# A change to a kernel

A Trainium2 kernel in raw Bass. Each change is traced through the code before it is run; then its result is given, and at the end why.

## The inputs

The reference program's inputs, by name, type and shape:

~~~text
x: float32 [32, 112, 512]
ctx_2048: float32 [32, 375, 512]
mask_Bx1xSxS2_ff0: float32 [32, 1, 112, 375]
L0_xattn_Wq: float32 [512, 512]
L0_xattn_bq: float32 [512]
L0_xattn_Wk: float32 [512, 128]
L0_xattn_bk: float32 [128]
L0_xattn_Wv: float32 [512, 128]
L0_xattn_bv: float32 [128]
L0_xattn_Wo: float32 [512, 512]
L0_xattn_bo: float32 [512]
L0_xattn_gamma: float32 [512]
L0_xattn_beta: float32 [512]
L1_xattn_Wq: float32 [512, 512]
L1_xattn_bq: float32 [512]
L1_xattn_Wk: float32 [512, 128]
L1_xattn_bk: float32 [128]
L1_xattn_Wv: float32 [512, 128]
L1_xattn_bv: float32 [128]
L1_xattn_Wo: float32 [512, 512]
L1_xattn_bo: float32 [512]
L1_xattn_gamma: float32 [512]
L1_xattn_beta: float32 [512]
~~~

## The kernel

This version passes the check below. Parts that the changes do not touch are left out, as marked.

~~~python
import concourse.bass as bass
from concourse import mybir
from contextlib import ExitStack
F32 = mybir.dt.float32
BF16 = mybir.dt.bfloat16
U32 = mybir.dt.uint32
I32 = mybir.dt.int32
ALU = mybir.AluOpType
ACT = mybir.ActivationFunctionType
AX_X = mybir.AxisListType.X
B, S, S2, D = 32, 112, 375, 512
NH, NKV, HD = 32, 8, 16
NG = NH // NKV
LAYERS = 2
PAR = 2
P = 128
DC = D // P
KC = 3
KCS = S2 // KC
GL = NG * S
SCALE = float(HD) ** -0.5
EPS = 1e-6
LOWEST = -3.0e38
UNITS = LAYERS * B // PAR
PER = B // PAR
TERMS = [(0, 0), (0, 1), (1, 0), (1, 1), (0, 2), (2, 0)]
NT = len(TERMS)
KT = NT * HD
PARTS = 3
KM = KT + PARTS
MLOADS = 4
MROW = B * S * S2 // (MLOADS * KCS)
BLOADS = 4
BROW = B * S * S2 // (BLOADS * P)
assert MROW * MLOADS * KCS == B * S * S2 == BROW * BLOADS * P
PIECES = 12
HALF = PIECES // 2
PAIRS = NH // 2
PAIRS_AT = [2, 1, 2, 2, 0, 1, 1, 1, 2, 2, 1, 1]
PAIR0 = [sum(PAIRS_AT[:k]) for k in range(PIECES + 1)]
HH = NH // 2
NSTACK = 2 * NT
assert KCS * KC == S2 and PAIR0[-1] == PAIRS and KM <= P and PAIR0[7] >= PAIRS // 2
def units(p, i):
    main = i
    ahead = i + p
    post = i - 1 + p
    proj = i + 1
    stored = i - 1
    return main, ahead, post, proj, stored
def exists(p, i):
    return tuple(0 <= n < UNITS for n in units(p, i))
def layers(p, i):
    return tuple(0 if n < PER else 1 for n in units(p, i))
def starts_layer(p, i):
    return isinstance(i, int) and (p, i) == (0, PER - 1)
def need(eng, sem, value):
    if isinstance(value, int) and value <= 0:
        return
    eng.wait_ge(sem, value)
def piece(k):
    half, chunk, pair = k // HALF, (k % HALF) // 2, k % 2
    return chunk, [4 * half + 2 * pair + j for j in range(2)]
def cross_attention_two_layers(nc, xT_d, x_d, ctxT_d, mask_d, mflat_d, W, out):
    y_d = nc.dram_tensor("y_mid", (B, S, D), F32, kind="Internal").ap()
    yT_d = nc.dram_tensor("yT_mid", (B, P, DC * S), F32, kind="Internal").ap()
    mbits_d = mflat_d.rearrange("n p m -> (n p m)").rearrange("(n p m) -> n p m", n=BLOADS, p=P)
    with ExitStack() as ctx:
        def sb(name, shape, dt=F32):
            return ctx.enter_context(nc.sbuf_tensor(name, shape, dt))
        def ps(name, shape, dt=F32):
            return ctx.enter_context(nc.psum_tensor(name, shape, dt))
        def sem(name):
            return ctx.enter_context(nc.semaphore(name))
        def two(make, name, *a):
            return [make(f"{name}{n}", *a) for n in range(2)]
        wq = two(sb, "wq", [P, DC, NG, P])
        wk = two(sb, "wk", [P, DC, P])
# ... lines 79 to 82 left out
        bk = two(sb, "bk", [P, 1])
# ... lines 84 to 87 left out
        ident = sb("ident", [P, P])
        ident4 = sb("ident4", [S, NG, S])
        negident = sb("negident", [S, S], BF16)
# ... lines 91 to 95 left out
        mcol = sb("mcol", [P, 1])
        mrow = sb("mrow", [1, 2])
        mflag = sb("mflag", [1, 1], I32)
        ctxT = two(sb, "ctxT", [P, DC, S2])
        xT = two(sb, "xT", [P, DC, S])
        xin = two(sb, "xin", [S, D])
        mask = two(sb, "mask", [S, S2])
        qf = sb("qf", [P, GL])
        qr = sb("qr", [P, GL])
        qp = sb("qp", [P, PARTS, GL], BF16)
        kf = sb("kf", [P, S2])
        kr = sb("kr", [P, S2])
        kp = two(sb, "kp", [P, PARTS, S2], BF16)
        qs = two(sb, "qs", [P, NKV, GL], BF16)
        ks = two(sb, "ks", [P, NKV, S2], BF16)
        vs = two(sb, "vs", [KCS, KC, NKV, HD, 2])
        scratch = sb("scratch", [S, 2, S2])
        mx = two(sb, "mx", [S, NH])
        mr = sb("mr", [S, HH])
        mp = sb("mp", [S, PARTS, HH], BF16)
        mT = sb("mT", [PARTS * HH, S], BF16)
        probs = sb("probs", [P, PIECES, 2, GL])
        mbits = probs[:, :, :, :].rearrange("p a b c -> p (a b c)").bitcast(U32)
        oraw = [sb(f"oraw{h}", [P, GL]) for h in range(2)]
        oc = sb("oc", [P, GL])
        osum = sb("osum", [P, GL])
        orec = sb("orec", [P, GL])
        on = sb("on", [P, GL])
        res = sb("res", [S, D])
        tsum = sb("tsum", [S, D])
# ... lines 126 to 131 left out
        yT = sb("yT", [P, DC, S])
        sc = ps("sc", [P, 2, 512])
        ms = [ps(f"ms{h}", [P, 2, 512]) for h in range(2)]
        pv = ps("pv", [P, 512])
        job = ps("job", [P, 512])
# ... lines 137 to 141 left out
        ids = sem("ids")
        idd = sem("idd")
        warm_set = sem("warm_set")
        flag_col = sem("flag_col")
        flag_row = sem("flag_row")
        flag_ok = sem("flag_ok")
# ... lines 148 to 155 left out
        t_ps = two(sem, "t_ps")
        mt_ps = two(sem, "mt_ps")
        k_evac = two(sem, "k_evac")
# ... lines 159 to 168 left out
        yT_ready = two(sem, "yT_ready")
# ... lines 170 to 179 left out
        pv_evac = [two(sem, f"pv_evac{p}") for p in range(2)]
# ... lines 181 to 191 left out
        yT_out = two(sem, "yT_out")
        NK, NQ, NW = 2, 2, (6, 10)
        block = ctx.enter_context(nc.Block())
        @block.sync
        def _(sp):
            def count(value):
                return value if isinstance(value, int) else sp.snap(value)
            def batch(p, n, layer):
                return count(2 * n + p - B * layer)
            def load_ctx(p, n, layer):
                b, before = batch(p, n, layer), count(n)
                need(sp, v_ps[p], before)
                need(sp, k_ps[p], before)
                sp.dma_start(ctxT[p][:, :, :].rearrange("p a b -> p (a b)"), ctxT_d[b]).then_inc(ctx_in[p], 16)
            def load_mask(p, n, layer):
                b, before = batch(p, n, layer), count(PIECES * n)
                need(sp, sc_ps[p], before)
                sp.dma_start(mask[p][:, :], mask_d[b]).then_inc(mask_in[p], 16)
            def load_xT(p, n, layer):
                b, before = batch(p, n, layer), count(n)
                turned = count(16 * (n - PER) + 16) if layer == 1 else 0
                need(sp, q_ps[p], before)
                need(sp, yT_out[p], turned)
                src = xT_d if layer == 0 else yT_d
                sp.dma_start(xT[p][:, :, :].rearrange("p a b -> p (a b)"), src[b]).then_inc(xT_in[p], 16)
            def load_x(p, n, layer):
                b, before, half = batch(p, n, layer), count(n), count(PIECES * n + HALF)
                stored = count(16 * (n - PER) + 16) if layer == 1 else 0
                sp.wait_ge(sc_ps[p], half)
                need(sp, res_ready[p], before)
                need(sp, y_out[p], stored)
                src = x_d if layer == 0 else y_d
                sp.dma_start(xin[p][:, :], src[b]).then_inc(x_in[p], 16)
            def store_y(p, n, layer):
                b, made = batch(p, n, layer), count(n + 1)
                sp.wait_ge(y_ready[p], made)
                dst = y_d if layer == 0 else out
                sp.dma_start(dst[b], y[p][:, :]).then_inc(y_out[p], 16)
            def store_yT(p, n):
                b, made = batch(p, n, 0), count(n + 1)
                sp.wait_ge(yT_ready[p], made)
                sp.dma_start(yT_d[b], yT[:, :, :].rearrange("p a b -> p (a b)")).then_inc(yT_out[p], 16)
            def stack_terms(p, h, dst, src, which, of=range(PARTS)):
                for t, parts in enumerate(TERMS):
                    if parts[which] not in of:
                        continue
                    sp.dma_start(dst[HD * t:HD * t + HD, 4 * h:4 * h + 4, :].rearrange("d g n -> d (g n)"),
                                 src[64 * h:64 * h + 64, parts[which], :]).then_inc(stack[p][h], 16)
            def max_rows(p, h, value):
                sp.wait_ge(mt_evac[p], value)
                sp.dma_start(qs[p][KT:KM, 4 * h:4 * h + 4, :].rearrange("p g n -> p (g n)"), mT[:, :])\
                  .then_inc(m_rows[p][h], 16)
            def outputs(p, h, value):
                sp.wait_ge(pv_evac[p][h], value)
                sp.dma_start(osum[64 * h:64 * h + 64, :], oraw[h][1::2, :]).then_inc(sum_in[p], 16)
                sp.dma_start(oc[64 * h:64 * h + 64, :], oraw[h][0::2, :]).then_inc(o_in[p], 16)
            def slot(p, i, has, lay):
                main, ahead, post, proj, stored = units(p, i)
                m_ok, a_ok, p_ok, j_ok, s_ok = has
# ... lines 251 to 298 left out
            def load_rows(L):
                for dst, key in ((bv, "bv"), (bo, "bo"), (gamma, "gamma"), (beta, "beta")):
                    n = dst[L].shape[0]
                    sp.dma_start(dst[L][:, :], W[L][key].to_broadcast([n, dst[L].shape[1]])).then_inc(w_in[L], 16)
            def load_wk(L, landed):
                sp.dma_start(wk[L][:, :, :].rearrange("p a b -> p (a b)"), W[L]["Wk"]).then_inc(landed, 16)
                sp.dma_start(bk[L][:, :], W[L]["bk"]).then_inc(landed, 16)
            def load_wq(L, landed):
                sp.dma_start(wq[L][:, :, :, :].rearrange("p a b c -> p (a b c)"), W[L]["Wq"]).then_inc(landed, 16)
                sp.dma_start(bq[L][:, :], W[L]["bq"]).then_inc(landed, 16)
            def load_wvo(L):
                sp.dma_start(wv[L][:, :, :].rearrange("p a b -> p (a b)"), W[L]["Wv"]).then_inc(w_in[L], 16)
                sp.dma_start(wo[L][:, :, :].rearrange("p a b -> p (a b)"), W[L]["Wo"]).then_inc(w_in[L], 16)
# ... lines 312 to 323 left out
            for p in range(PAR):
                sp.wait_ge(y_out[p], 16 * UNITS)
        @block.gpsimd
        def _(pool):
            nc.gpsimd.memset(ident[:, :], 0.0).then_inc(ids, 1)
            nc.gpsimd.memset(ident4[:, :, :], 0.0).then_inc(ids, 1)
            nc.gpsimd.memset(negident[:, :], 0.0).then_inc(ids, 1)
            nc.gpsimd.memset(zero[:, :], 0.0).then_inc(ids, 1)
            nc.gpsimd.memset(neghalf[:, :], -0.5).then_inc(ids, 1)
            pool.wait_ge(ids, 5)
            nc.gpsimd.affine_select(out=ident[:, :], in_=ident[:, :], compare_op=ALU.not_equal, fill=1.0,
                                    base=0, pattern=[[-1, P]], channel_multiplier=1).then_inc(idd, 1)
            nc.gpsimd.affine_select(out=ident4[:, :, :], in_=ident4[:, :, :], compare_op=ALU.not_equal, fill=1.0,
                                    base=0, pattern=[[0, NG], [-1, S]], channel_multiplier=1).then_inc(idd, 1)
            nc.gpsimd.affine_select(out=negident[:, :], in_=negident[:, :], compare_op=ALU.not_equal, fill=-1.0,
                                    base=0, pattern=[[-1, S]], channel_multiplier=1).then_inc(idd, 1)
            def slot(p, i, has, lay):
                main, ahead, post, proj, stored = units(p, i)
                m_ok, a_ok, p_ok, j_ok, s_ok = has
                o = 1 - p
                if starts_layer(p, i):
                    pool.wait_ge(w_in[1], 16 * NW[1])
                def max_parts(u, h, n, before):
                    cols = mx[u][:, HH * h:HH * h + HH]
                    done = 4 * (2 * n + h)
                    pool.wait_ge(max_done[u], PAIRS * n + PAIRS // 2 * (h + 1))
                    if before is not None:
                        pool.wait_ge(mt_ps[before[0]], before[1])
                    nc.gpsimd.tensor_tensor(mp[:, 0, :], cols, zero[:, :].to_broadcast([S, HH]), ALU.add).then_inc(m_part[u], 1)
                    pool.wait_ge(m_part[u], done + 1)
                    nc.gpsimd.tensor_tensor(mr[:, :], cols, mp[:, 0, :], ALU.subtract).then_inc(m_part[u], 1)
                    pool.wait_ge(m_part[u], done + 2)
                    nc.gpsimd.tensor_tensor(mp[:, 1, :], mr[:, :], zero[:, :].to_broadcast([S, HH]), ALU.add).then_inc(m_part[u], 1)
                    pool.wait_ge(m_part[u], done + 3)
                    nc.gpsimd.tensor_tensor(mp[:, 2, :], mr[:, :], mp[:, 1, :], ALU.subtract)\
                      .then_inc(m_part[u], 1)
                def weighted(h):
                    cols = slice(GL // 2 * h, GL // 2 * (h + 1))
                    if h == 0:
                        pool.wait_ge(o_in[o], 32 * (post + 1))
                    pool.wait_ge(o_rec[o], 4 * post + 2 * h + 2)
                    nc.gpsimd.tensor_tensor(on[:, cols], oc[:, cols], orec[:, cols], ALU.mult).then_inc(on_ready[o], 1)
                if m_ok:
                    max_parts(p, 1, main, (p, 2 * main + 1))
                if s_ok:
                    pool.wait_ge(ln[p], 3 * (stored + 1))
                    nc.gpsimd.tensor_tensor(rstd[:, :], veps[:, :], neghalf[:, :], ALU.pow).then_inc(rs_ready[p], 1)
                if p_ok:
                    pool.wait_ge(x_in[o], 16 * (post + 1))
                    if s_ok:
                        pool.wait_ge(o_evac[p], stored + 1)
                    nc.gpsimd.tensor_tensor(res[:, :], xin[o][:, :], bo[lay[2]][:, :], ALU.add).then_inc(res_ready[o], 1)
                if j_ok:
                    pool.wait_ge(k_p1[p], proj + 1)
                    nc.gpsimd.tensor_tensor(kr[:, :], kf[:, :], kp[p][:, 0, :], ALU.subtract).then_inc(k_r[p], 1)
                    pool.wait_ge(k_p2[p], proj + 1)
                    nc.gpsimd.tensor_tensor(kp[p][:, 2, :], kr[:, :], kp[p][:, 1, :], ALU.subtract).then_inc(k_p3[p], 1)
                if p_ok:
                    weighted(0)
                if a_ok:
                    max_parts(o, 0, ahead, (p, 2 * main + 2) if m_ok else None)
                if j_ok:
                    for h in range(2):
                        cols = slice(GL // 2 * h, GL // 2 * (h + 1))
                        pool.wait_ge(q_p1[p], 2 * proj + h + 1)
                        nc.gpsimd.tensor_tensor(qr[:, cols], qf[:, cols], qp[:, 0, cols], ALU.subtract)\
                          .then_inc(q_r[p], 1)
                if p_ok:
                    weighted(1)
                if j_ok:
                    for h in range(2):
                        cols = slice(GL // 2 * h, GL // 2 * (h + 1))
                        pool.wait_ge(q_p2[p], 2 * proj + h + 1)
                        nc.gpsimd.tensor_tensor(qp[:, 2, cols], qr[:, cols], qp[:, 1, cols], ALU.subtract)\
                          .then_inc(q_p3[p], 1)
            pool.wait_ge(w_in[0], 16 * NW[0])
            run(pool, slot)
        @block.scalar
        def _(act):
            def slot(p, i, has, lay):
# ... lines 404 to 406 left out
                if starts_layer(p, i):
                    act.wait_ge(w_in[1], 16 * NW[1])
                    act.wait_ge(consts, 3)
                def exp(k):
                    if not m_ok:
                        return
                    act.wait_ge(sc_ps[p], PIECES * main + k + 1)
                    if k == 0 and p_ok:
                        act.wait_ge(pv_ps[o], 2 * post + 1)
                    if k == HALF and p_ok:
                        act.wait_ge(pv_ps[o], 2 * post + 2)
                    nc.scalar.activation(probs[0:KCS, k, :, :], sc[0:KCS, :, 0:GL], ACT.Exp)\
                      .then_inc(exp_done[p], 1)
                def pv_out(u, h, n, before):
                    act.wait_ge(pv_ps[u], 2 * n + h + 1)
                    if before is not None:
                        need(act, sum_in[1 - u], 32 * before)
                        need(act, o_in[1 - u], 32 * before)
                    nc.scalar.copy(oraw[h][:, :], pv[:, 0:GL]).then_inc(pv_evac[u][h], 1)
                def m_out(u, h, n, before):
                    act.wait_ge(mt_ps[u], 2 * n + h + 1)
                    if before is not None:
                        need(act, m_rows[before[0]][1 - h], 16 * before[1])
                    nc.scalar.copy(mT[:, :], job[0:PARTS * HH, 0:S]).then_inc(mt_evac[u], 1)
                for k in range(PIECES):
                    exp(k)
                    if k == 0 and p_ok:
                        pv_out(o, 1, post, post + o)
                    if k == 4 and j_ok:
                        act.wait_ge(k_ps[p], proj + 1)
                        if a_ok:
                            act.wait_ge(k_r[o], ahead + 1)
                        if m_ok:
                            act.wait_ge(stack[p][0], 16 * NSTACK * (main + 1))
                            act.wait_ge(stack[p][1], 16 * NSTACK * (main + 1))
                        nc.scalar.activation(kf[:, :], job[:, 0:S2], ACT.Identity, bias=bk[lay[3]][:, 0:1])\
                          .then_inc(k_evac[p], 1)
                        act.wait_ge(k_evac[p], proj + 1)
                        nc.scalar.copy(kp[p][:, 0, :], kf[:, :]).then_inc(k_p1[p], 1)
                    if k == 3 and m_ok:
                        m_out(p, 1, main, (p, main + 1))
                    if k == 5 and j_ok:
                        act.wait_ge(k_r[p], proj + 1)
                        nc.scalar.copy(kp[p][:, 1, :], kr[:, :]).then_inc(k_p2[p], 1)
                    if k == 6 and j_ok:
                        act.wait_ge(q_ps[p], proj + 1)
                        if a_ok:
                            act.wait_ge(q_r[o], 2 * (ahead + 1))
                            act.wait_ge(stack[o][0], 16 * NSTACK * (ahead + 1))
                            act.wait_ge(stack[o][1], 16 * NSTACK * (ahead + 1))
                        for c in range(NG):
                            nc.scalar.activation(qf[:, S * c:S * c + S], job[:, S * c:S * c + S], ACT.Identity,
                                                 bias=bqs[lay[3]][:, c:c + 1], scale=SCALE).then_inc(q_evac[p], 1)
                        for h in range(2):
                            cols = slice(GL // 2 * h, GL // 2 * (h + 1))
                            act.wait_ge(q_evac[p], NG * proj + 2 * h + 2)
                            nc.scalar.copy(qp[:, 0, cols], qf[:, cols]).then_inc(q_p1[p], 1)
                    if k == 7 and m_ok:
                        pv_out(p, 0, main, main + p if p_ok else None)
                    if k == 7 and s_ok and lay[4] == 0:
                        act.wait_ge(t_ps[p], stored + 1)
                        if not isinstance(stored, int) or 2 * stored + p > 0:
                            need(act, yT_out[o], 16 * (stored + p))
                        nc.scalar.copy(yT[:, :, :].rearrange("p a b -> p (a b)"), job[:, 0:GL])\
                          .then_inc(yT_ready[p], 1)
                    if k == 8 and a_ok:
                        m_out(o, 0, ahead, (p, main + 1) if m_ok else None)
                    if k == 8 and j_ok:
                        for h in range(2):
                            cols = slice(GL // 2 * h, GL // 2 * (h + 1))
                            act.wait_ge(q_r[p], 2 * proj + h + 1)
                            nc.scalar.copy(qp[:, 1, cols], qr[:, cols]).then_inc(q_p2[p], 1)
            act.wait_ge(warm_set, 1)
            nc.scalar.activation(warm[:, :], warm[:, :], ACT.Exp)
            act.wait_ge(w_k, 16 * NK)
            act.wait_ge(consts, 2)
            run(act, slot)
        @block.vector
        def _(dve):
            nc.vector.memset(warm[:, :], 0.0).then_inc(warm_set, 1)
            for p in range(PAR):
                nc.vector.memset(qs[p][:, :, :].bitcast(U32), 0)
                nc.vector.memset(ks[p][:, :, :], 1.0)
                last = nc.vector.memset(vs[p][:, :, :, :, 1], 1.0)
            last.then_inc(consts, 1)
            dve.wait_ge(w_q, 16 * NQ)
            nc.vector.tensor_scalar(bqs[0][:, :], bq[0][:, :], SCALE, None, ALU.mult).then_inc(consts, 1)
            for n in range(BLOADS):
                dve.wait_ge(mf_in[n], 16)
                nc.vector.tensor_reduce(mcols[:, n:n + 1], mbits[:, BROW * n:BROW * (n + 1)], AX_X, ALU.max).then_inc(flag_col, 1)
            dve.wait_ge(flag_col, BLOADS)
            nc.vector.tensor_reduce(mcol[:, :], mcols[:, :], AX_X, ALU.max).then_inc(flag_col, 1)
            dve.wait_ge(flag_row, 1)
            nc.vector.tensor_reduce(mrow[:, 0:1], pv[0:1, 0:P], AX_X, ALU.max).then_inc(flag_ok, 1)
            dve.wait_ge(flag_ok, 1)
            nc.vector.tensor_scalar(mflag[:, :], mrow[:, 0:1], 0.0, None, ALU.is_gt).then_inc(flag_ok, 1)
            dve.wait_ge(w_in[0], 16 * NW[0])
            def slots(masked):
                def slot(p, i, has, lay):
                    main, ahead, post, proj, stored = units(p, i)
                    m_ok, a_ok, p_ok, j_ok, s_ok = has
                    o = 1 - p
                    if starts_layer(p, i + 1):
                        dve.wait_ge(w_in[1], 16 * NW[1])
                        nc.vector.tensor_scalar(bqs[1][:, :], bq[1][:, :], SCALE, None, ALU.mult).then_inc(consts, 1)
                    def maximum(j):
                        dve.wait_ge(ms_ps[o], PAIRS * ahead + j + 1)
                        if masked:
                            nc.vector.tensor_tensor(scratch[:, :, :], ms[j % 2][0:S, :, 0:S2],
                                                    mask[o][:, :].unsqueeze(1).to_broadcast([S, 2, S2]), ALU.add)\
                              .then_inc(m_masked[o], 1)
                            dve.wait_ge(m_masked[o], PAIRS * ahead + j + 1)
                            nc.vector.tensor_reduce(mx[o][:, 2 * j:2 * j + 2], scratch[:, :, :], AX_X, ALU.max)\
                              .then_inc(max_done[o], 1)
                            dve.wait_ge(max_done[o], PAIRS * ahead + j + 1)
                        else:
                            nc.vector.tensor_reduce(mx[o][:, 2 * j:2 * j + 2], ms[j % 2][0:S, :, 0:S2], AX_X, ALU.max)\
                              .then_inc(max_done[o], 1)
                    def values():
                        dve.wait_ge(v_ps[o], ahead + 1)
                        if p_ok:
                            dve.wait_ge(pv_ps[o], 2 * (post + 1))
                        nc.vector.tensor_tensor(
                            vs[o][:, :, :, :, 0], job[0:KCS, 0:KC * P].rearrange("p (c g d) -> p c g d", c=KC, d=HD),
                            bv[lay[1]][:, :].rearrange("p (g d) -> p g d", d=HD).unsqueeze(1)
                            .to_broadcast([KCS, KC, NKV, HD]), ALU.add).then_inc(v_ready[o], 1)
                    def reciprocal(n):
                        if n == 0:
                            dve.wait_ge(sum_in[o], 32 * (post + 1))
                        nc.vector.reciprocal(orec[:, S * n:S * n + S], osum[:, S * n:S * n + S])\
                          .then_inc(o_rec[o], 1)
                    def residual():
                        dve.wait_ge(o_ps[p], stored + 1)
                        dve.wait_ge(res_ready[p], stored + 1)
                        nc.vector.tensor_tensor(tsum[:, :], job[0:S, 0:D], res[:, :], ALU.add)\
                          .then_inc(o_evac[p], 1)
                    def statistics():
                        dve.wait_ge(o_evac[p], stored + 1)
                        nc.vector.bn_stats(stats[:, :], tsum[:, :]).then_inc(ln[p], 1)
                    def deviation():
                        dve.wait_ge(ln[p], 3 * stored + 1)
                        nc.vector.memset(pause[:, :], 0.0)
                        nc.vector.bn_aggr(mv[:, :], stats[:, :]).then_inc(ln[p], 1)
                        dve.wait_ge(ln[p], 3 * stored + 2)
                        nc.vector.tensor_scalar(veps[:, :], mv[:, 1:2], EPS, None, ALU.add).then_inc(ln[p], 1)
                    def centred():
                        nc.vector.scalar_tensor_tensor(out=zg[:, :], in0=tsum[:, :], scalar=mv[:, 0:1], in1=gamma[lay[4]][:, :],
                                                       op0=ALU.subtract, op1=ALU.mult).then_inc(zg_ready[p], 1)
                    def result_rows():
                        dve.wait_ge(rs_ready[p], stored + 1)
                        dve.wait_ge(zg_ready[p], stored + 1)
                        need(dve, y_out[p], 16 * stored)
                        if not isinstance(stored, int) or 0 < stored <= PER:
                            need(dve, t_ps[p], stored if lay[4] == 0 else PER)
                        nc.vector.scalar_tensor_tensor(out=y[p][:, :], in0=zg[:, :], scalar=rstd[:, 0:1], in1=beta[lay[4]][:, :],
                                                       op0=ALU.mult, op1=ALU.add).then_inc(y_ready[p], 1)
                    for k in range(PIECES):
                        if k == 0 and a_ok and masked:
                            dve.wait_ge(mask_in[o], 16 * (ahead + 1))
                        if k == 7 and a_ok and not masked:
                            dve.wait_ge(mask_in[o], 16 * (ahead + 1))
                        for step in range(max(PAIRS_AT[k], 1)):
                            if a_ok and step < PAIRS_AT[k]:
                                maximum(PAIR0[k] + step)
                            if k == 0 and step == 0 and s_ok:
                                residual()
                            if k == 1 and s_ok:
                                statistics()
                                deviation()
                            if k == 2 and step == 0 and a_ok:
                                values()
                            if k == 2 and step == 1 and s_ok:
                                centred()
                            if k == 3 and step == 0 and s_ok:
                                result_rows()
                            if k == 4 and p_ok:
                                reciprocal(0)
                            if k == 5 and p_ok:
                                reciprocal(1)
                            if k == 6 and p_ok:
                                reciprocal(2)
                            if k == 7 and p_ok:
                                reciprocal(3)
                return slot
            dve.wait_ge(flag_ok, 2)
            any_mask = dve.value_load(mflag[0:1, 0:1], min_val=0, max_val=1)
            with dve.If(any_mask == 0):
# ... lines 594 to 597 left out
        def _(pe):
            def slots(masked):
                def slot(p, i, has, lay):
# ... lines 601 to 603 left out
                    if starts_layer(p, i):
                        pe.wait_ge(w_in[1], 16 * NW[1])
                    job_free = [(o_evac[p], stored + 1) if s_ok else (mt_evac[p], 2 * main + 1) if m_ok else None]
                    def take_job_bank():
                        if job_free[0] is not None:
                            pe.wait_ge(*job_free[0])
                    def scores(k):
                        chunk, groups = piece(k)
                        if k == 0 or k == HALF:
                            pe.wait_ge(m_rows[p][k // HALF], 16 * (main + 1))
                        if k > 0:
                            pe.wait_ge(exp_done[p], PIECES * main + k)
                        elif p_ok:
                            pe.wait_ge(exp_done[o], PIECES * (post + 1))
                        rows = slice(KCS * chunk, KCS * chunk + KCS)
                        for j, g in enumerate(groups):
                            last = nc.tensor.matmul(sc[0:KCS, j, 0:GL], ks[p][0:KM, g, rows], qs[p][0:KM, g, :],
                                                    start=True, stop=not masked)
                            if masked:
                                last = nc.tensor.matmul(sc[0:KCS, j, 0:GL], mask[p][:, rows],
                                                        ident4[:, :, :].rearrange("p c l -> p (c l)"),
                                                        start=False, stop=True)
                        last.then_inc(sc_ps[p], 1)
                    def maximum(j):
                        if j % (PAIRS // 2) == 0:
                            pe.wait_ge(stack[o][2 * j // PAIRS], 16 * NSTACK * (ahead + 1))
                        if j >= 2:
                            pe.wait_ge(max_done[o], PAIRS * ahead + j - 1)
                        elif m_ok:
                            pe.wait_ge(max_done[p], PAIRS * main + PAIRS - 1 + j)
                        for n in range(2):
                            g, c = (2 * j + n) // NG, (2 * j + n) % NG
                            last = nc.tensor.matmul(ms[j % 2][0:S, n, 0:S2], qs[o][0:KT, g, S * c:S * c + S], ks[o][0:KT, g, :],
                                                    start=True, stop=True)
                        last.then_inc(ms_ps[o], 1)
                    def values(u, h, n, before):
                        if h == 0:
                            pe.wait_ge(v_ready[u], n + 1)
                        if before is not None:
                            need(pe, pv_evac[before[0]][1 - h], before[1])
                        for chunk in range(KC):
                            pe.wait_ge(exp_done[u], PIECES * n + HALF * h + 2 * chunk + 2)
                            for j in range(4):
                                last = nc.tensor.matmul(pv[32 * j:32 * j + 32, 0:GL],
                                                        vs[u][:, chunk, 4 * h + j, :, :].rearrange("s d two -> s (d two)"),
                                                        probs[0:KCS, HALF * h + 2 * chunk + j // 2, j % 2, :],
                                                        start=(chunk == 0), stop=(chunk == KC - 1))
                        last.then_inc(pv_ps[u], 1)
                    def max_columns(u, h, n):
                        take_job_bank()
                        pe.wait_ge(m_part[u], 4 * (2 * n + h + 1))
                        nc.tensor.matmul(job[0:PARTS * HH, 0:S], mp[:, :, :].rearrange("p a b -> p (a b)"), negident[:, :],
                                         start=True, stop=True).then_inc(mt_ps[u], 1)
                        job_free[0] = (mt_evac[u], 2 * n + h + 1)
                    def project_values(chunks):
                        if 0 in chunks:
                            take_job_bank()
                        for c in chunks:
                            for t in range(DC):
                                last = nc.tensor.matmul(job[0:KCS, P * c:P * c + P], ctxT[o][:, t, KCS * c:KCS * c + KCS],
                                                        wv[lay[1]][:, t, :], start=(t == 0), stop=(t == DC - 1))
                        if KC - 1 in chunks:
                            last.then_inc(v_ps[o], 1)
                            job_free[0] = (v_ready[o], ahead + 1)
                    def project_keys(chunks):
                        if 0 in chunks:
                            take_job_bank()
                            pe.wait_ge(ctx_in[p], 16 * (proj + 1))
                        for t in chunks:
                            last = nc.tensor.matmul(job[:, 0:S2], wk[lay[3]][:, t, :], ctxT[p][:, t, :],
                                                    start=(t == 0), stop=(t == DC - 1))
                        if DC - 1 in chunks:
                            last.then_inc(k_ps[p], 1)
                            job_free[0] = (k_evac[p], proj + 1)
                    def project_outputs(heads):
                        if 0 in heads:
                            take_job_bank()
                            pe.wait_ge(on_ready[o], 2 * post + 1)
                        if 2 in heads:
                            pe.wait_ge(on_ready[o], 2 * post + 2)
                        for c in heads:
                            last = nc.tensor.matmul(job[0:S, 0:D], on[:, S * c:S * c + S], wo[lay[2]][:, c, :],
                                                    start=(c == 0), stop=(c == NG - 1))
                        if NG - 1 in heads:
                            last.then_inc(o_ps[o], 1)
                            job_free[0] = (o_evac[o], post + 1)
                    def transpose_rows():
                        take_job_bank()
                        pe.wait_ge(y_ready[p], stored + 1)
                        for t in range(DC):
                            last = nc.tensor.transpose(job[:, S * t:S * t + S], y[p][:, P * t:P * t + P], ident[0:S, 0:S])
                        last.then_inc(t_ps[p], 1)
                        job_free[0] = (yT_ready[p], stored + 1)
                    def project_queries(heads):
                        if 0 in heads:
                            take_job_bank()
                            pe.wait_ge(xT_in[p], 16 * (proj + 1))
                        for c in heads:
                            for t in range(DC):
                                last = nc.tensor.matmul(job[:, S * c:S * c + S], wq[lay[3]][:, t, c, :], xT[p][:, t, :],
                                                        start=(t == 0), stop=(t == DC - 1))
                        if NG - 1 in heads:
                            last.then_inc(q_ps[p], 1)
                            job_free[0] = (q_evac[p], NG * (proj + 1))
                    for k in range(PIECES):
                        pairs = iter(range(PAIR0[k], PAIR0[k + 1]) if a_ok else ())
                        def next_maximum():
                            for j in [j for _, j in zip(range(1), pairs)]:
                                maximum(j)
                        if m_ok:
                            scores(k)
                        next_maximum()
                        if k == 0 and p_ok:
                            values(o, 1, post, (o, post + 1))
                        if k == 1 and a_ok:
                            project_values((0, 1))
                        if k == 2 and a_ok:
                            project_values((2,))
                        if k == 3 and m_ok:
                            max_columns(p, 1, main)
                        if k == 4 and j_ok:
                            project_keys((1, 2, 3))
                        if k == 5 and j_ok:
                            project_queries((0, 1))
                        if k == 6 and j_ok:
                            project_queries((2, 3))
                        if k == 7 and m_ok:
                            values(p, 0, main, (o, post + 1) if p_ok else None)
                        if k == 7 and s_ok and lay[4] == 0:
                            transpose_rows()
                        if k == 8 and a_ok:
                            max_columns(o, 0, ahead)
                        if k == 9 and p_ok:
                            project_outputs((0,))
                        if k == 10 and p_ok:
                            project_outputs((1, 2))
                        if k == 11 and p_ok:
                            project_outputs((3,))
                        next_maximum()
                        if k == 3 and j_ok:
                            project_keys((0,))
                return slot
            pe.wait_ge(idd, 3)
            pe.wait_ge(w_k, 16 * NK)
            pe.wait_ge(w_q, 16 * NQ)
            slots(False)(*FIRST, exists(*FIRST), layers(*FIRST))
            pe.wait_ge(idd, 3)
            pe.wait_ge(flag_col, BLOADS + 1)
            nc.tensor.transpose(pv[0:1, 0:P], mcol[:, :], ident[:, :]).then_inc(flag_row, 1)
            pe.wait_ge(w_in[0], 16 * NW[0])
            pe.wait_ge(flag_ok, 2)
            any_mask = pe.value_load(mflag[0:1, 0:1], min_val=0, max_val=1)
            with pe.If(any_mask == 0):
                run(pe, slots(False), after=FIRST)
            with pe.Else():
                run(pe, slots(True), after=FIRST)
FIRST = (0, -1)
def run(eng, slot, after=None):
    def at(i):
        for p in range(PAR):
            if (p, i) != after:
                slot(p, i, exists(p, i), layers(p, i))
    def loop(first, end, layer):
        with eng.Fori(first, end) as i:
            for p in range(PAR):
                slot(p, i, (True,) * 5, (layer,) * 5)
# ... lines 770 to 777 left out
def kernel(**inputs):
# ... lines 779 to 783 left out
    def put(name, a):
        a = np.ascontiguousarray(a)
        arrays["in_" + name] = a
        return nc.dram_tensor("in_" + name, a.shape, mybir.dt.from_np(a.dtype), kind="ExternalInput").ap()
# ... lines 788 to 795 left out
    W = []
# ... lines 797 to 811 left out
    out = nc.dram_tensor("out", (B, S, D), F32, kind="ExternalOutput").ap()
# ... lines 813 to 816 left out
~~~

## The check

Each version is built for the chip and then run in the instruction-level simulator with its race detector on. The run must end, and the outputs must be finite and agree with the reference within bounds. A version can fail by a data race, a semaphore race, a deadlock, NaN or inf, wrong values, a read of memory that it has not written, or a refusal by the build. The simulator fills memory that was never written with NaN and refuses most reads of bytes that still belong to an earlier tile.

## Change 1, to the kernel above

~~~diff
--- before.py
+++ after.py
@@ -112,7 +112,8 @@
         scratch = sb("scratch", [S, 2, S2])
         mx = two(sb, "mx", [S, NH])
         mr = sb("mr", [S, HH])
-        mp = sb("mp", [S, PARTS, HH], BF16)
+        mwide = sb("mwide", [S, P], BF16)
+        mp = mwide[:, 0:PARTS * HH].rearrange("p (a b) -> p a b", a=PARTS)
         mT = sb("mT", [PARTS * HH, S], BF16)
         probs = sb("probs", [P, PIECES, 2, GL])
         mbits = probs[:, :, :, :].rearrange("p a b c -> p (a b c)").bitcast(U32)
@@ -330,7 +331,8 @@
             nc.gpsimd.memset(negident[:, :], 0.0).then_inc(ids, 1)
             nc.gpsimd.memset(zero[:, :], 0.0).then_inc(ids, 1)
             nc.gpsimd.memset(neghalf[:, :], -0.5).then_inc(ids, 1)
-            pool.wait_ge(ids, 5)
+            nc.gpsimd.memset(mwide[:, :], 0.0).then_inc(ids, 1)
+            pool.wait_ge(ids, 6)
             nc.gpsimd.affine_select(out=ident[:, :], in_=ident[:, :], compare_op=ALU.not_equal, fill=1.0,
                                     base=0, pattern=[[-1, P]], channel_multiplier=1).then_inc(idd, 1)
             nc.gpsimd.affine_select(out=ident4[:, :, :], in_=ident4[:, :, :], compare_op=ALU.not_equal, fill=1.0,
@@ -439,7 +441,7 @@
                         if m_ok:
                             act.wait_ge(stack[p][0], 16 * NSTACK * (main + 1))
                             act.wait_ge(stack[p][1], 16 * NSTACK * (main + 1))
-                        nc.scalar.activation(kf[:, :], job[:, 0:S2], ACT.Identity, bias=bk[lay[3]][:, 0:1])\
+                        nc.scalar.activation(kf[:, :], pv[:, 0:S2], ACT.Identity, bias=bk[lay[3]][:, 0:1])\
                           .then_inc(k_evac[p], 1)
                         act.wait_ge(k_evac[p], proj + 1)
                         nc.scalar.copy(kp[p][:, 0, :], kf[:, :]).then_inc(k_p1[p], 1)
@@ -448,6 +450,12 @@
                     if k == 5 and j_ok:
                         act.wait_ge(k_r[p], proj + 1)
                         nc.scalar.copy(kp[p][:, 1, :], kr[:, :]).then_inc(k_p2[p], 1)
+                    if k == 6 and s_ok and lay[4] == 0:
+                        act.wait_ge(t_ps[p], stored + 1)
+                        if not isinstance(stored, int) or 2 * stored + p > 0:
+                            need(act, yT_out[o], 16 * (stored + p))
+                        nc.scalar.copy(yT[:, :, :].rearrange("p a b -> p (a b)"), pv[:, 0:GL])\
+                          .then_inc(yT_ready[p], 1)
                     if k == 6 and j_ok:
                         act.wait_ge(q_ps[p], proj + 1)
                         if a_ok:
@@ -463,13 +471,7 @@
                             nc.scalar.copy(qp[:, 0, cols], qf[:, cols]).then_inc(q_p1[p], 1)
                     if k == 7 and m_ok:
                         pv_out(p, 0, main, main + p if p_ok else None)
-                    if k == 7 and s_ok and lay[4] == 0:
-                        act.wait_ge(t_ps[p], stored + 1)
-                        if not isinstance(stored, int) or 2 * stored + p > 0:
-                            need(act, yT_out[o], 16 * (stored + p))
-                        nc.scalar.copy(yT[:, :, :].rearrange("p a b -> p (a b)"), job[:, 0:GL])\
-                          .then_inc(yT_ready[p], 1)
-                    if k == 8 and a_ok:
+                    if k == 7 and a_ok:
                         m_out(o, 0, ahead, (p, main + 1) if m_ok else None)
                     if k == 8 and j_ok:
                         for h in range(2):
@@ -570,14 +572,12 @@
                                 maximum(PAIR0[k] + step)
                             if k == 0 and step == 0 and s_ok:
                                 residual()
-                            if k == 1 and s_ok:
                                 statistics()
                                 deviation()
                             if k == 2 and step == 0 and a_ok:
                                 values()
-                            if k == 2 and step == 1 and s_ok:
+                            if k == 4 and s_ok:
                                 centred()
-                            if k == 3 and step == 0 and s_ok:
                                 result_rows()
                             if k == 4 and p_ok:
                                 reciprocal(0)
@@ -636,11 +636,17 @@
                             last = nc.tensor.matmul(ms[j % 2][0:S, n, 0:S2], qs[o][0:KT, g, S * c:S * c + S], ks[o][0:KT, g, :],
                                                     start=True, stop=True)
                         last.then_inc(ms_ps[o], 1)
-                    def values(u, h, n, before):
-                        if h == 0:
+                    def values(u, h, n):
+                        if h == 1:
+                            pe.wait_ge(pv_evac[u][0], n + 1)
+                        else:
                             pe.wait_ge(v_ready[u], n + 1)
-                        if before is not None:
-                            need(pe, pv_evac[before[0]][1 - h], before[1])
+                            if s_ok and lay[4] == 0:
+                                pe.wait_ge(yT_ready[p], stored + 1)
+                            elif j_ok:
+                                pe.wait_ge(k_evac[p], proj + 1)
+                            elif p_ok:
+                                pe.wait_ge(pv_evac[o][1], post + 1)
                         for chunk in range(KC):
                             pe.wait_ge(exp_done[u], PIECES * n + HALF * h + 2 * chunk + 2)
                             for j in range(4):
@@ -652,7 +658,7 @@
                     def max_columns(u, h, n):
                         take_job_bank()
                         pe.wait_ge(m_part[u], 4 * (2 * n + h + 1))
-                        nc.tensor.matmul(job[0:PARTS * HH, 0:S], mp[:, :, :].rearrange("p a b -> p (a b)"), negident[:, :],
+                        nc.tensor.matmul(job[:, 0:S], mwide[:, :], negident[:, :],
                                          start=True, stop=True).then_inc(mt_ps[u], 1)
                         job_free[0] = (mt_evac[u], 2 * n + h + 1)
                     def project_values(chunks):
@@ -667,14 +673,14 @@
                             job_free[0] = (v_ready[o], ahead + 1)
                     def project_keys(chunks):
                         if 0 in chunks:
-                            take_job_bank()
+                            if p_ok:
+                                pe.wait_ge(pv_evac[o][1], post + 1)
                             pe.wait_ge(ctx_in[p], 16 * (proj + 1))
                         for t in chunks:
-                            last = nc.tensor.matmul(job[:, 0:S2], wk[lay[3]][:, t, :], ctxT[p][:, t, :],
+                            last = nc.tensor.matmul(pv[:, 0:S2], wk[lay[3]][:, t, :], ctxT[p][:, t, :],
                                                     start=(t == 0), stop=(t == DC - 1))
                         if DC - 1 in chunks:
                             last.then_inc(k_ps[p], 1)
-                            job_free[0] = (k_evac[p], proj + 1)
                     def project_outputs(heads):
                         if 0 in heads:
                             take_job_bank()
@@ -688,12 +694,14 @@
                             last.then_inc(o_ps[o], 1)
                             job_free[0] = (o_evac[o], post + 1)
                     def transpose_rows():
-                        take_job_bank()
+                        if j_ok:
+                            pe.wait_ge(k_evac[p], proj + 1)
+                        elif p_ok:
+                            pe.wait_ge(pv_evac[o][1], post + 1)
                         pe.wait_ge(y_ready[p], stored + 1)
                         for t in range(DC):
-                            last = nc.tensor.transpose(job[:, S * t:S * t + S], y[p][:, P * t:P * t + P], ident[0:S, 0:S])
+                            last = nc.tensor.transpose(pv[:, S * t:S * t + S], y[p][:, P * t:P * t + P], ident[0:S, 0:S])
                         last.then_inc(t_ps[p], 1)
-                        job_free[0] = (yT_ready[p], stored + 1)
                     def project_queries(heads):
                         if 0 in heads:
                             take_job_bank()
@@ -714,7 +722,7 @@
                             scores(k)
                         next_maximum()
                         if k == 0 and p_ok:
-                            values(o, 1, post, (o, post + 1))
+                            values(o, 1, post)
                         if k == 1 and a_ok:
                             project_values((0, 1))
                         if k == 2 and a_ok:
@@ -725,20 +733,16 @@
                             project_keys((1, 2, 3))
                         if k == 5 and j_ok:
                             project_queries((0, 1))
+                        if k == 6 and s_ok and lay[4] == 0:
+                            transpose_rows()
                         if k == 6 and j_ok:
                             project_queries((2, 3))
                         if k == 7 and m_ok:
-                            values(p, 0, main, (o, post + 1) if p_ok else None)
-                        if k == 7 and s_ok and lay[4] == 0:
-                            transpose_rows()
-                        if k == 8 and a_ok:
+                            values(p, 0, main)
+                        if k == 7 and a_ok:
                             max_columns(o, 0, ahead)
-                        if k == 9 and p_ok:
-                            project_outputs((0,))
-                        if k == 10 and p_ok:
-                            project_outputs((1, 2))
-                        if k == 11 and p_ok:
-                            project_outputs((3,))
+                        if k >= 8 and p_ok:
+                            project_outputs((k - 8,))
                         next_maximum()
                         if k == 3 and j_ok:
                             project_keys((0,))
~~~

### Trace

1. The hunks in order.
   - `mwide` [112,128] BF16 replaces `mp`, which becomes a [112,3,16] view of columns 0:48.
   - Pool adds a memset of `mwide` and waits `ids` 6.
   - ACT reads keys from `pv[:, 0:S2]` instead of `job`.
   - ACT's yT copy moves from k 7 to k 6 and reads `pv`; `m_out(o, 0)` moves from k 8 to k 7.
   - DVE runs `statistics`/`deviation` at k 0 and `centred`/`result_rows` at k 4.
   - PE `values` gets new bank waits; `max_columns` writes all of `job[:, 0:S]`.
   - `project_keys` and `transpose_rows` move to `pv` and drop `take_job_bank` and `job_free`.
   - The transpose goes to k 6, `max_columns(o, 0)` to k 7, and `project_outputs` to one head each at k 8 to 11.

2. Is `mwide` initialised and legal? The matmul reads 128 columns, and columns 48:128 come only from the memset. Pool waits `ids` 6, then issues three `affine_select`s on `idd`; PE starts with `pe.wait_ge(idd, 3)`. The memset therefore precedes every PE read and every Pool write of `mp`. The shapes are lhsT [112,128], rhs [112,112], output [128,112], in one bank. `m_out` still reads rows 0:48. The rewrite of `mp` still waits `mt_ps`. This is closed by `pool.wait_ge(ids, 6)`.

3. Does DVE repeat or reorder anything? `PAIRS_AT[0]` is 2, but the block sits under `step == 0`. `PAIRS_AT[4]` is 0, so `max(...,1)` gives one trip. `centred` reads `mv` after `deviation` waited `ln` 3*stored+2. `result_rows` waits `rs_ready`; Pool makes that after `max_parts(p, 1, ...)`, which depends on the previous slot, and `ln`. No wait on a later PE step appears.

4. Can the moves deadlock? PE at k 6 needs `y_ready`, so DVE must have reached k 4, past pairs 0 to 6. PE issued those by k 3, since `PAIR0[4]` is 7. ACT k 6 needs `t_ps`, issued after `scores(6)`. That needs exp(5), already behind ACT, and `m_rows[p][1]`, which follows `mt_evac` from ACT k 3.
   PE k 7 `max_columns(o, 0)` needs `m_part`, so Pool must pass `weighted(0)` (reciprocals at DVE k 4 and 5) and pair 7 (PE k 5). ACT k 7 takes exp(7), `pv_out`, then `m_out`; PE issues scores(7), values, then max_columns. The orders match, and no printed cycle is found.

5. `job` after the removals: at k 3 `job_free` is `mt_evac[p]`; queries at k 5 take it, `max_columns(o, 0)` at k 7 waits `q_evac`, and outputs at k 8 wait `mt_evac[o]`. Head 2 at k 10 waits `on_ready` 2*post+2. The next slot begins with `(o_evac[p], stored + 1)`, the same unit: after slot (0,i) with post i-1 comes (1,i) with stored i-1. This holds.

6. `pv` in a middle slot: `values(o, 1)` waits `pv_evac[o][0]`; keys wait `pv_evac[o][1]`; the transpose waits `k_evac`; `values(p, 0)` waits `yT_ready`. In layer 1, where there is no transpose, `values(p, 0)` falls to `k_evac`. In the last slots, without proj, it falls to `pv_evac[o][1]`. Each bank user waits for the preceding reader.

7. `pv` in the first slots needs a hand run, since `p_ok` is false there. FIRST is (0,-1): main -1, ahead -1, post -2, proj 0, stored -2, so only `j_ok` holds. `project_keys((0,))` at k 3 waits just `ctx_in`; chunks 1 to 3 at k 4 end with `k_ps[0]` = 1. ACT waits `k_ps` and runs `activation(kf, pv[:, 0:S2], ...)`, incrementing `k_evac[0]` to 1.
   `project_queries` at k 5 calls `take_job_bank` with `job_free[0]` None, because the removed `job_free[0] = (k_evac[p], proj + 1)` used to supply the wait. PE therefore leaves FIRST without ever waiting for `k_evac[0]`.

8. What does PE do next to `pv`? The unchanged code after FIRST is:
   `pe.wait_ge(idd, 3)`, `pe.wait_ge(flag_col, BLOADS + 1)`, then `nc.tensor.transpose(pv[0:1, 0:P], mcol[:, :], ident[:, :])`.
   That writes partition 0, columns 0:128 of `pv`, which ACT's key activation reads as part of [128, 0:375]. Does `flag_col` 5 imply `k_evac[0]`? Its four first increments come from DVE after `mf_in[n]` 16, the fifth after `flag_col` 4. Before them DVE waits only `w_q`. None of these printed waits is made by ACT's key read. In the old code keys lay in `job`, so the bank was disjoint.

9. Could an unseen order supply it? The SP lines that issue the `mf_in` loads (312 to 323) are left out, so whether they follow a wait on key work is not shown. On the printed lines nothing joins ACT's read to PE's transpose. ACT also waits `consts` 2, which is upstream of the flag reductions and does not order its later read before them.

10. How bad is the overlap? The Trainium skill's PSUM page states that a TensorE write and a ScalarE read on one bank and quadrant at once raise a collision, and that the hardware does not arbitrate. DVE's `tensor_reduce(mrow, pv[0:1, 0:P])` then also reads the same bank beside ACT. Even if the large mask load makes the transpose late in time, no semaphore orders the pair.

11. Slot (1,-1): keys in `pv` come after `flag_ok` 2, so DVE's flag read is done; `maximum(0)` waits `stack[0][0]`, whose key terms follow `k_evac[0]`. Slot (0,0) is protected likewise by `stack[1][0]`. The gap is confined to the flag transpose.

12. Weighing: the operands, the middle slots and the reordered engines hold. The one printed fault is the flag transpose overwriting `pv` with no wait on `k_evac[0]`, met in the prologue before any output. The forecast is a data race on PSUM bank `pv` between PE's transpose and ACT's key activation; the remaining doubt is the unseen SP load order.

Verdict before the run: it fails with a data race (chance of passing: 24 in 100).

### Result

The version failed with a data race.

~~~text
PsumBankConflict: PSUM bank conflict (core 0): PE WRITE(pv) and the earlier Activation READ(pv) both use PSUM bank 6, partitions 0-31, and nothing orders them: the earlier instruction is Activation instruction #2 and engine PE is only synchronized with Activation instructions through #0.
Prior Instruction I-2295 : ACT Activation wait:S[k_ps0]>=1 out=[dt.float32@kf_set:[[375, 128], [1, 375]]] in=[dt.float32@pv_set:[[512, 128], [1, 375]], dt.float32@bk0_set:[[1, 128], [1, 1]], 1, 0] func=ActivationFunctionType.Identity  update:S[k_evac0]++1
Current Instruction I-7449 :  PE Matmult wait:S[flag_col]>=5 out=[dt.float32@pv_set:[[512, 1], [1, 128]]] in=[dt.float32@ident_set:[[128, 128], [1, 128]], dt.float32@mcol_set:[[1, 128], [1, 1]]] start_tensor_calc=True stop_tensor_calc=True is_transpose=True tile_size=(128, 32) tile_position=(0, 0)  update:S[flag_row]++1
~~~

## Trying a fix

Steps 7 to 9 found this fault. Activation instruction #2 is the key read of `pv` that raises `k_evac0`; PE instruction I-7449 is the flag transpose, waiting only `flag_col` 5. A repair can supply PE's wait for `k_evac[0]` at 1 before that transpose; later `pv` users already wait.

~~~diff
--- before.py
+++ after.py
@@ -754,4 +754,5 @@
             pe.wait_ge(idd, 3)
             pe.wait_ge(flag_col, BLOADS + 1)
+            pe.wait_ge(k_evac[0], 1)
             nc.tensor.transpose(pv[0:1, 0:P], mcol[:, :], ident[:, :]).then_inc(flag_row, 1)
             pe.wait_ge(w_in[0], 16 * NW[0])
~~~

The transpose now starts only after ACT has finished reading the first keys from `pv`. ACT's read needs `k_ps[0]`, issued in FIRST, and `consts` 2, raised before the flag work, so the wait closes no cycle. The next increment of `k_evac[0]` needs keys that PE projects later, so the count is safe. The remaining risk is a fault that the early stop hid in the moved steps, or in the SP order, which is left out. Chance of passing: 84 in 100.

The patched version passed the check.

The run confirms that the added wait on `k_evac[0]` removes the race and closes no cycle; the patched version was not run on a chip. It cures the fault and keeps the whole change. It gives up any overlap of the flag transpose with ACT's first key read. Restoring the `job_free[0]` record in `project_keys` would also supply the wait, but would hold the query projections back as well.

## Why change 1 failed

The Trainium skill's PSUM page gives the rule: TensorE writing and ScalarE reading one bank and quadrant at once collide, and the hardware does not arbitrate. Before the change the keys lay in `job`, so the flag's `pv` had no other user this early. A chip is exposed too: an overlap gives error 1004 and bad reads, and an early transpose overwrites partition 0 of the keys. Whether the two meet in time was not run.

The trace in hindsight. Steps 7 and 8 decided it, and both hold: step 7 found that PE leaves FIRST "without ever waiting for `k_evac[0]`", and step 8 matched the unchanged flag transpose to ACT's read.

Step 9 left a doubt over the left-out SP lines. The result settles it, since the checker found PE synchronized with ACT only through #0. Step 10's further overlap, DVE's flag read beside ACT's, is not named by the message. The added wait orders that read too, because DVE waits for `flag_row`, which the transpose raises. Step 4's absence of a cycle and the later `pv` order in steps 6 and 11 fit the patched version, which keeps all that code and passes.

To carry over. When work moves into another PSUM bank, list every user of that bank, one-off prologue uses in unchanged code included, and check that each neighbouring pair on different engines is ordered, by one wait or by a chain of waits. When a `job_free` style record is deleted, check in the first slot, where optional stages are absent, what still waits for that reader.
